# A change to a kernel

A Trainium2 kernel in raw Bass. Each change is traced through the code before it is run; then its result is given, and at the end why.

## The inputs

From the reference program:

~~~python
kernel_name = 'mk_gnn_preln_d4_gnn_r8_22ed6f'
~~~

The reference program's inputs, by name, type and shape:

~~~text
x: float32 [6250, 64]
src: int32 [200000]
dst: int32 [200000]
edge_attr_16: float32 [200000, 16]
edge_attr_8: float32 [200000, 8]
edge_weight: float32 [200000]
L0_gnn_W: float32 [3, 64, 64]
L0_gnn_b: float32 [3, 64]
L1_gnn_W1: float32 [64, 80]
L1_gnn_W2: float32 [64, 64]
L1_gnn_att_l: float32 [64]
L1_gnn_att_r: float32 [64]
L1_gnn_bias: float32 [64]
L1_gnn_ln_gamma: float32 [64]
L1_gnn_ln_beta: float32 [64]
L2_gnn_W1: float32 [136, 64]
L2_gnn_b1: float32 [64]
L2_gnn_W2: float32 [64, 64]
L2_gnn_b2: float32 [64]
L3_gnn_W: float32 [64, 64]
L3_gnn_attn_l: float32 [64]
L3_gnn_attn_r: float32 [64]
L3_gnn_bias: float32 [64]
~~~

## The kernel

This version passes the check below. Parts that the changes do not touch are left out, as marked.

~~~python
import math
from contextlib import ExitStack
import numpy as np
import concourse.bass as bass
from concourse import mybir
F32 = mybir.dt.float32
I32 = mybir.dt.int32
BF16 = mybir.dt.bfloat16
ALU = mybir.AluOpType
ACT = mybir.ActivationFunctionType
AX = mybir.AxisListType
P = 128
N_NODES = 6250
N_EDGES = 200000
D = 64
LAYERS = 3
D16, D8 = 16, 8
T = -(-N_NODES // P)
TP = -(-T // 4) * 4
# ... lines 20 to 25 stand in the diff
CA = 4
BODY_A = 8
NGR = KC // 2
NCH = NGR // BODY
NG = -(-(-(-N_EDGES // GE) + T - 1) // BODY) * BODY
PLACED = [2, 3, 5, 9, 15, 15]
TABLES_AT = 2
ACT_BINS = 28
NS = 2 * 1024
SCHED = 7
SCHED_A = 4
PAY = 32
NO_DST = 8192
W_AT, SRC_AT, DST_AT, E16_AT, E8_AT = 0, 1, 2, 3, 19
ROW = D + 1
NGA = KC // CA
NA = -(-(-(-N_EDGES // (CA * P)) + T - 1) // BODY_A) * BODY_A
ITER_A = NA // BODY_A
RING_A = 8
PEELED_A = 9
RING = 4
COLS = RING * 2 * BODY
ITER = NG // BODY
PASSES = 6
PIECE = BODY
AHEAD = 2
ON_CHIP = 5
ON_CHIP_E = 2
RING_E = 7
SLOTS = 6
TILES_C = 5
TILES_A_STEP = 4
STEPS_N = TP // 4
PAD_TILES = TP - T
NO_SCORE = -2.0 ** 60
BIG = 2.0 ** 100
START = 2.0 ** 90
MAX_NORM = 1.0 - 0.004
ATANH_MAX = math.atanh(MAX_NORM)
LN_EPS = 1e-5
assert RING_A * 2 * BODY * ROW <= COLS * ROW + 2 * TP * D + TP * ROW
assert STEPS_N % 2 == 1 and KC % (2 * BODY) == 0 and NCH % RING == 1
assert NCH * BODY_A == NGA and (NCH - PEELED_A) % RING_A == 0 and NA - NGA <= RING_A * BODY_A - 2 * BODY_A
assert P * SCHED_A >= NA + BODY_A and NGA < 512 and ITER_A == NCH + 6
assert NG - NGR <= RING * BODY - BODY and NG - NGR >= T - 1
assert max(PLACED) * 2 * SLAB <= 512 and sum(PLACED) * 2 * SLAB == KC and KC % (2 * SLAB) == 0
assert NS * P >= N_EDGES and P * SCHED >= NG + BODY and NCH == ITER - 3
C_ID, C_TRI, C_IOTA, C_ONE, C_BIN, C_GRP = 0, P, 2 * P, 3 * P, 4 * P, 4 * P + NB
C_GRP_A = C_GRP + SCHED
C_PAD = C_GRP_A + SCHED_A
C_MID = C_PAD + PAD_TILES
C_ROW = C_MID + NB
C_ALL = C_ROW + 1
B_GCN, B_BIAS, B_GAMMA, B_BETA, B_B1, B_B2, B_BIAS3 = 0, 3, 4, 5, 6, 7, 8
N_ROWS = 9
N_SMALL = 40
def need(eng, sem, value):
    if isinstance(value, int) and value <= 0:
        return
    eng.wait_ge(sem, value)
class Own:
    def __init__(self, eng, sem):
        self.eng, self.sem, self.n = eng, sem, 0
    def wait(self, back=0):
        need(self.eng, self.sem, self.n - back)
    def count(self, instruction):
        instruction.then_inc(self.sem, 1)
        self.n = self.n + 1
def build(nc, d, out):
    with ExitStack() as ctx:
        def sb(name, shape, dt=F32):
            return ctx.enter_context(nc.sbuf_tensor(name, shape, dt))
        def sem(name):
            return ctx.enter_context(nc.semaphore(name))
        X = sb("X", [P, TP, D])
        MASK_END = CA * NA
        EB_END = MASK_END + BODY * 2 * D8
        G_START = max(EB_END, 7 * KC - COLS * ROW)
        UZ_START = G_START + COLS * ROW
        Y_START = UZ_START + 2 * TP * D
# ... lines 106 to 123 left out
        SRC = sb("SRC", [P, KC + 2 * BODY], I32)
# ... lines 125 to 127 left out
        bucket, mask, signs, rank, dst_raw, pos, pos_hi = (area[:, i * KC:(i + 1) * KC] for i in range(7))
# ... lines 129 to 137 left out
        slab = y_flat[:, 0:2 * SLAB * PAY].rearrange("p (h s c) -> p h s c", h=2, c=PAY)
        slab_pos = sb("slab_pos", [P, 2, SLAB], I32)
# ... lines 140 to 194 left out
        EL = sb("EL", [P, 8, CA])
        words6 = sb("words6", [P, 8, 7])
        upper6 = words6[:, :, :].rearrange("p r k -> p (r k)").bitcast(BF16).rearrange("p (r k h) -> p r k h", k=7, h=2)
        both = sb("both", [P, 2, CA, 2])
        er4 = sb("er4", [P, TP, 4])
        er3 = sb("er3", [P, TP, 3], BF16)
        E8S = sb("E8S", [P, 8, P], BF16)
        small_ring = {n: sb("r_" + n, [P, 8]) for n in ("dm", "corr", "gm", "a1", "a2")}
        V = sb("V", [P, 4, 2, P])
        V_A = V[:, :, :, :].rearrange("p r s c -> p (r s c)").rearrange("p (r s c) -> p r s c", r=2, s=CA)
        RES = sb("RES", [P, LAG + NA + BODY_A])
        RESw = sb("RESw", [P, BODY_A + LAG])
        DLw = sb("DLw", [P, 2 * BODY])
        u_, w_, arg_ = (sb("e_" + n, [P, 8, CA]) for n in ("u", "w", "arg"))
        oh_flat = OH[:, :, :, :].rearrange("p q s c -> p (q s c)")
        H = oh_flat[:, 0:4 * 2 * D].rearrange("p (r s c) -> p r s c", s=2, c=D)
        RB = oh_flat[:, 8 * D:8 * D + 4 * 3 * ROW].bitcast(BF16).rearrange("p (r s k c) -> p r s k c", s=2, k=3, c=ROW)
        ZR = sb("ZR", [P, 4, 2, ROW])
        ZR_A = ZR[:, :, :, :].rearrange("p r s c -> p (r s c)").rearrange("p (r s c) -> p r s c", r=2, s=CA)
        v_flat = V[:, :, :, :].rearrange("p r s c -> p (r s c)")
        gid = v_flat[:, 0:NG]
        E8P = v_flat.bitcast(BF16).rearrange("p (g k c) -> p g k c", k=8, c=2 * D8)
        e8_flat = v_flat.bitcast(BF16).rearrange("p (g c) -> p g c", c=P)
        e8_rest = prod16
        we_f, we_rest = oh_flat[:, 0:P].rearrange("p (h c) -> p h c", h=2), oh_flat[:, P:2 * P]
        we_parts = oh_flat[:, 2 * P:4 * P].bitcast(BF16).rearrange("p (k c) -> p k c", c=P)
        we_low = oh_flat[:, 4 * P:4 * P + 2]
        E8T = sb("E8T", [P, 4, P], BF16)
        chosen = sb("chosen", [P, ON_CHIP])
        code = OHB[:, :, :, :].rearrange("p q s c -> p (q s c)")[:, 0:ON_CHIP * P]
        tile_rows = [t_.bitcast(BF16) if t_ is v_flat else t_ for t_ in
                     (OHT[:, :, :].rearrange("p r e -> p (r e)"), v_flat)]
        parts_e = [Z[:, :, :].rearrange("p t c -> p (t c)").bitcast(BF16)[:, 0:34 * 3 * D].rearrange("p (t k c) -> p t k c", k=3, c=D),
                   W[:, :].bitcast(BF16)[:, 0:(T - 34) * 3 * D].rearrange("p (t k c) -> p t k c", k=3, c=D)]
        chosen_e = chosen[:, 0:ON_CHIP_E]
        zr_flat = ZR[:, :, :, :].rearrange("p r s c -> p (r s c)").bitcast(BF16)
        oh_tail = oh_flat[:, 8 * D + 4 * 3 * ROW:8 * P * 2].bitcast(BF16)
        code_e = oh_tail[:, 0:ON_CHIP_E * P]
        odd_tiles = list(range(1, T, 2))
        even_tiles = list(range(0, T, 2))
        def tile_hot_e(t):
            r = t % RING_E
            if r < 4:
                return zr_flat[:, r * ON_CHIP_E * P:(r + 1) * ON_CHIP_E * P]
            return oh_tail[:, (r - 3) * ON_CHIP_E * P:(r - 2) * ON_CHIP_E * P]
        def table_part_e(t):
            return (parts_e[0][:, t, :, :] if t < 34 else parts_e[1][:, t - 34, :, :]).rearrange("p k c -> p (k c)")
        def tile_hot(t):
            at = t % SLOTS // 2 * (ON_CHIP * P)
            return tile_rows[t % 2][:, at:at + ON_CHIP * P]
        u_parts = U[:, :, :].rearrange("p t c -> p (t c)").bitcast(BF16).rearrange("p (k t c) -> p k t c", k=2, c=D)
        Z3 = [u_parts[:, 0, :, :], u_parts[:, 1, :, :],
              EAV[:, 0:TP * D // 2].bitcast(BF16).rearrange("p (t c) -> p t c", c=D)]
        bank = [ctx.enter_context(nc.psum_tensor(f"bank{i}", [P, 512], F32)) for i in range(8)]
        ps_x = [bank[0], bank[1]]
        ps_m = [bank[2], bank[7]]
        ps_e = [bank[3], bank[4]]
        ps_a = [bank[5], bank[6]]
        ps_tt = [bank[5], bank[0]]
        ps_ty = [bank[6], bank[1]]
        ps_code = [bank[4][:, c * P:(c + 1) * P] for c in range(4)] + [bank[1][:, 0:P]]
        ps_rows = [bank[2], bank[3], bank[7], bank[0]]
        ps_code_e, ps_rows_e = bank[1], bank[0]
        packed = nc.dram_tensor("packed", (P, NS, PAY), F32).ap()
        e8_items = nc.dram_tensor("e8_items", (P, NG * 2 * D8), F32).ap()
        packed_rows = packed.rearrange("p s c -> (p s) c")
        packed_groups = packed.rearrange("p (g s) c -> p g s c", s=2)
        packed_groups_a = packed.rearrange("p (g s) c -> p g s c", s=CA)
        table = nc.dram_tensor("table", (P * TP, ROW), F32).ap()
        sched_d = nc.dram_tensor("sched_d", (P * SCHED,), I32).ap()
        sched_ad = nc.dram_tensor("sched_ad", (P * SCHED_A,), I32).ap()
        s_const, s_w, s_x, s_dst = sem("s_const"), sem("s_w"), sem("s_x"), sem("s_dst")
        first_rows = sem("first_rows")
        s_gid, win_done = sem("s_gid"), sem("win_done")
        cleared, quads_made = sem("cleared"), sem("quads_made")
        e8_out = [sem("e8_out0"), sem("e8_out1")]
        e8_in, group_in, src_made, rows_here = sem("e8_in"), sem("group_in"), sem("src_made"), sem("rows_here")
        dve_done = sem("dve_done")
        counted, prefixes = sem("counted"), sem("prefixes")
        bucket_made, signs_summed = sem("bucket_made"), sem("signs_summed")
# ... lines 275 to 281 stand in the diff
        fn_arg, fn_res = sem("fn_arg"), sem("fn_res")
        mm_src, tr_ready = sem("mm_src"), sem("tr_ready")
        blocks_made = sem("blocks_made")
        ut_ready, y_ready, y_copied = sem("ut_ready"), sem("y_ready"), sem("y_copied")
        table_made, table_stored = sem("table_made"), sem("table_stored")
        idx_ready = [sem("idx_ready0"), sem("idx_ready1")]
        gathered = [[sem(f"gathered{h}_{q}") for q in range(BODY)] for h in (0, 1, 2)]
        taken_e, squared_e, tile_made_e, tile_ready_e = sem("taken_e"), sem("squared_e"), sem("tile_made_e"), sem("tile_ready_e")
        chosen_ready_e, code_spread_e, code_ready_e = sem("chosen_ready_e"), sem("code_spread_e"), sem("code_ready_e")
        tile_used_e = sem("tile_used_e")
        go = sem("go")
        oh_ready, el_ready, x_ready = sem("oh_ready"), sem("el_ready"), sem("x_ready")
        mt_ready, v_ready, of_edge = sem("mt_ready"), sem("v_ready"), sem("of_edge")
        a_done, b_done, e_done, h_done = sem("a_done"), sem("b_done"), sem("e_done"), sem("h_done")
        last_made, split_made = sem("last_made"), sem("split_made")
        rest_done, split_done = sem("rest_done"), sem("split_done")
        dm_done = sem("dm_done")
        shift_ready, arg_ready, p_ready = sem("shift_ready"), sem("arg_ready"), sem("p_ready")
        zr_ready, agg_ready, acc_done = sem("zr_ready"), sem("agg_ready"), sem("acc_done")
        oht_ready, pre_ready, r_ready = sem("oht_ready"), sem("pre_ready"), sem("r_ready")
        out_made, out_stored = sem("out_made"), sem("out_stored")
        chosen_ready, code_spread, code_ready = sem("chosen_ready"), sem("code_spread"), sem("code_ready")
        tile_ready, tile_used = sem("tile_ready"), sem("tile_used")
        taken = [sem(f"taken{k}") for k in range(3)]
        GCN, ATT, MLP = "gcn", "att", "mlp"
        PLAN = [(GCN, 0), (GCN, NG), (GCN, 2 * NG), (ATT, 0), (MLP, 0), (ATT, NA)]
        SLOPES = {3: 0.01, 5: 0.2}
        def n_items(n):
            return NA if PLAN[n][0] == ATT else NG
        ITEMS_BEFORE = [sum(n_items(m) for m in range(n)) for n in range(PASSES)]
        ROWS_BEFORE = [sum(NGA if PLAN[m][0] == ATT else NGR for m in range(n)) for n in range(PASSES + 1)]
        SHARED = {3: 0, 4: NA, 5: NA + NG}
        WINDOWS = {3: 0, 4: 2 * ITER_A + 1, 5: 2 * ITER_A + 1 + ITER}
        def fetched(n):
            return BODY - {GCN: ON_CHIP, MLP: ON_CHIP_E, ATT: 0}[PLAN[n][0]] // 2
        LANDS = [0, 0, 0, 1, 2, 1]
        def landed(n):
            return 32 * NCH * LANDS[:n].count(LANDS[n])
        def row_place(c):
            return (2, 0) if c == 0 else ((c - 1) // 2, (c - 1) % 2 * 3 * D)
        def steps(eng, body, lag, on_chip=False):
            for u in range(BODY):
                body(u, 0, on_chip)
            if on_chip:
                with nc.Fori(1, NCH, engines=[eng.engine], hint_back_edge=True) as i:
                    body(None, i, True)
            with nc.Fori(NCH if on_chip else 1, ITER, engines=[eng.engine], hint_back_edge=True) as i:
                body(None, i, False)
            for u in range(lag):
                body(u, ITER, False)
        TOP = T * 1024 + 1023
        def steps_a(eng, body, lag):
            for first in range(2):
                for u in range(BODY_A):
                    body(u, first)
            with nc.Fori(2, ITER_A, engines=[eng.engine], hint_back_edge=True) as i:
                body(None, i)
            for u in range(lag):
                body(u, ITER_A)
        class Tiles:
            def __init__(self, words, bits):
                self.words, self.bits = words, bits
            def __getitem__(self, at):
                return self.words[at] >> self.bits
        class Slots:
            def __init__(self, words):
                self.words = words
            def __getitem__(self, at):
                return self.words[at] & 63
        loads = [0]
        def values(eng, what, n, top):
            loads[0] += 1
            regs = [eng.alloc_register(f"v{loads[0]}_{j}") for j in range(n)]
            eng.load(regs, what)
            return [eng.snap(r, donate=True, min_val=0, max_val=top) for r in regs]
        def items_of(eng, i, back, top):
            return values(eng, sched[0:1, ds(i * BODY + (LAG - back), BODY + back)], BODY + back, top)
        def quads_of(eng, i):
            return values(eng, quads[0:1, ds(i * (BODY // 4), BODY // 4 + 1)], BODY // 4 + 1, NGR - 1)
        def need_rows(eng, n, quad, u, i):
            if u % 4 == 1 or (u == 0 and isinstance(i, int)):
                eng.wait_ge(rows_here, (quad[(u + 3) // 4] & 1023) + (ROWS_BEFORE[n] + 1))
        def ds(start, size):
            return slice(start, start + size) if isinstance(start, int) else bass.ds(start, size)
        block = ctx.enter_context(nc.Block())
        @block.sync
        def _(sp):
            sp.dma_start(const[:, :], d["constants"]).then_inc(s_const, 16)
            sp.dma_start(dst_raw, d["dst"]).then_inc(s_dst, 16)
            small_loads = [
                (rows[:, :, :], d["rows_b"]),
                (W1_1[:, :], d["w1_1"]), (att_l[:, :], d["att_l"]),
                (att3[:, :], d["att3"]),
            ]
            for h in range(2):
                at = slice(h * D, (h + 1) * D)
                small_loads += [
                    (W0T[at, :, :], d["w0t"]), (W0P[at, :, h, 0:D], d["w0t"]),
                    (W1_1s[:, h, :], d["w1_1"][:, 0:D]), (W3T[:, h, :], d["w3t"]),
                    (RW1[at, h, 0:D], d["w1_2t"]), (RW1[at, h, D + 1:D + 2], d["att_r"]),
                    (RW2[at, h, 0:D], d["w2_1"][0:D, :]), (RW2[at, h, D:2 * D], d["w2_1"][D:2 * D, :]),
                    (W2_2[at, h, :], d["w2_2"]), (RW3[at, h, 0:D], d["w3"]),
                ]
                for k in range(h * D8, P, 2 * D8):
                    small_loads.append((we_f[k:k + D8, h, :], d["w2_1"][2 * D:2 * D + D8, :]))
            sp.wait_ge(cleared, 1)
            for to, what in small_loads:
                sp.dma_start(to, what).then_inc(s_w, 16)
            sp.dma_start(gid, d["group_ids"]).then_inc(s_gid, 16)
            sp.dma_start(X[:, 0:T, :], d["x"]).then_inc(s_x, 16)
            sp.wait_ge(pos_made, 1)
            for h in range(2):
                sp.dma_start(slab[:, h, :, :], d["payload"][:, h * SLAB:(h + 1) * SLAB, :]).then_inc(slab_in[h], 16)
                sp.dma_start(slab_pos[:, h, :], pos[:, h * SLAB:(h + 1) * SLAB]).then_inc(slab_in[h], 16)
            for j in range(len(PLACED)):
                if j == TABLES_AT:
                    sp.wait_ge(sched_made, 2)
                    sp.dma_start(sched_d.rearrange("(p j) -> p j", p=P), sched_i[:, :]).then_inc(sched_stored, 16)
                    sp.wait_ge(sched_stored, 16)
                    sp.dma_start(sched[0:1, LAG:LAG + P * SCHED], sched_d.rearrange("(a n) -> a n", a=1)).then_inc(sched_loaded, 16)
                    sp.dma_start(sched_ad.rearrange("(p j) -> p j", p=P), sched_ai[:, :]).then_inc(sched_stored, 16)
                    sp.wait_ge(sched_stored, 32)
                    sp.dma_start(sched_a[0:1, LAG:LAG + P * SCHED_A], sched_ad.rearrange("(a n) -> a n", a=1)).then_inc(sched_loaded, 16)
# ... lines 405 to 411 stand in the diff
            for n in range(PASSES):
                sp.wait_ge(table_made, n + 1)
                sp.dma_start(table.rearrange("(p t) c -> p (t c)", p=P),
                             (Y if n else ACC)[:, :, :].rearrange("p t c -> p (t c)")).then_inc(table_stored, 16)
                def indices(i, h):
                    if n == 0:
                        sp.wait_ge(src_made, i + 1)
                    sp.dma_start(idx[:, h, :], SRC[:, ds(i * (2 * BODY) + BODY * h, BODY)]).then_inc(idx_ready[h], 16)
                def rows_of(i, last):
                    for h in range(2):
                        end = min(BODY // 2 * (h + 1), fetched(n))
                        for q in range(BODY // 2 * h, end):
                            if PLAN[n][0] == GCN and q == end - 1 and h == 1:
                                sp.wait_ge(gathered[LANDS[n]][q], i * 16 + (landed(n) // 2 + 16))
                                continue
                            sp.wait_ge(gathered[LANDS[n]][q], i * 32 + (landed(n) + 32))
                            if PLAN[n][0] != ATT or q % 2 == 1:
                                sp.sem_inc(rows_here, 1)
                        if not last:
                            indices(i + 1, h)
                    if PLAN[n][0] == GCN:
                        sp.wait_ge(taken[2], i + (n * NCH + 1))
                        sp.sem_inc(rows_here, 1)
                    for q in range(fetched(n), BODY):
                        if PLAN[n][0] == GCN:
                            sp.wait_ge(taken[q - fetched(n)], i + (n * NCH + 1))
                        else:
                            sp.wait_ge(taken_e, i + 1)
                        sp.sem_inc(rows_here, 1)
                for h in range(2):
                    indices(0, h)
                with sp.Fori(0, NCH - 1) as i:
                    rows_of(i, False)
                rows_of(NCH - 1, True)
            sp.wait_ge(out_made, 1)
            full = N_NODES // P
            sp.dma_start(out[0:full * P, :].rearrange("(t p) c -> p t c", p=P), X[:, 0:full, :]).then_inc(out_stored, 16)
            sp.dma_start(out[full * P:N_NODES, :], X[0:N_NODES - full * P, full, :]).then_inc(out_stored, 16)
# ... lines 450 to 463 stand in the diff
                pool.wait_ge(table_stored, 16 * (n + 1))
                def gathers(i, slot):
                    for h in range(2):
                        pool.wait_ge(idx_ready[h], i * 16 + 16 * (n * NCH + 1))
                        for q in range(BODY // 2 * h, min(BODY // 2 * (h + 1), fetched(n))):
                            if kind != ATT:
# ... lines 470 to 475 stand in the diff
                                pool.indirect_dma_start(
                                    out=(GA if kind == ATT else G)[:, slot * 2 * BODY + 2 * q + c, :], out_offset=None, in_=table,
                                    in_offset=bass.IndirectOffsetOnAxis(ap=idx[:, h, j:j + 1], axis=0),
                                ).then_inc(gathered[LANDS[n]][q], 16)
                if kind == ATT:
                    for c in range(PEELED_A):
                        gathers(c, c % RING_A)
                    with pool.Fori(0, (NCH - PEELED_A) // RING_A) as i:
                        for k in range(RING_A):
                            gathers(i * RING_A + (PEELED_A + k), (PEELED_A + k) % RING_A)
                    continue
                gathers(0, 0)
                with pool.Fori(0, NCH // RING) as i:
                    for k in range(RING):
                        gathers(i * RING + (k + 1), (k + 1) % RING)
        @block.vector
        def _(v):
            own = Own(v, dve_done)
            def upper(word):
                return word.bitcast(BF16)[:, 1:2]
            asked = [0]
            mm_asked = [0]
            def ask(instruction):
                instruction.then_inc(fn_arg, 1)
                asked[0] += 1
                v.wait_ge(fn_res, asked[0])
            def nodes(tile):
                return tile[:, :]
            def wide(tile):
                return tile[:, :].unsqueeze(2).to_broadcast([P, TP, D])
            def row_of(r):
                return rows[:, r, :].unsqueeze(1).to_broadcast([P, TP, D])
            A, R = small["arg"], small["res"]
            def reduce64(to, what):
                own.wait()
                own.count(v.tensor_reduce(to, what, AX.X, ALU.add))
            def tt(to, a, b, op):
                own.wait()
                own.count(v.tensor_tensor(to, a, b, op))
            def ts(to, a, s1, s2, op0, op1=ALU.bypass):
                own.wait()
                own.count(v.tensor_scalar(to, a, s1, s2, op0, op1))
            def stt(to, a, s, b, op0, op1):
                own.wait()
                own.count(v.scalar_tensor_tensor(to, a, s, b, op0, op1))
            def recip(to, a):
                own.wait()
                own.count(v.reciprocal(to, a))
            def move(to, a):
                return v.tensor_scalar(to, a, 1.0, None, ALU.mult)
            for w in (W0P[:, :, :, :], RW1[:, :, :], RW2[:, :, :], W2_2[:, :, :], RW3[:, :, :]):
                own.count(v.memset(w, 0.0))
            own.wait()
            v.memset(we_f, 0.0).then_inc(cleared, 1)
            v.wait_ge(s_const, 16)
            own.count(v.memset(X[:, T:TP, :], 0.0))
            own.count(v.memset(sched[:, :], 0))
            own.count(v.memset(sched_a[:, :], 0))
            own.count(v.memset(SRC[:, KC:], 0))
            own.count(v.memset(rank, 0.0))
            own.count(v.tensor_copy(iota_b[:, :], iota))
            own.count(v.tensor_copy(ident_b[:, :], ident))
            v.wait_ge(s_dst, 16)
            own.count(v.tensor_scalar(pos_hi, dst_raw, 7, None, ALU.logical_shift_right))
            own.wait()
            v.tensor_scalar(bucket, pos_hi, float(T), None, ALU.min).then_inc(bucket_made, 1)
            v.wait_ge(bucket_made, 1)
            low = NB - ACT_BINS
            at0 = own.n
            with v.Fori(0, low) as b:
                own.n = b + at0
                own.wait()
                own.count(v.tensor_scalar(mask, bucket, bins[:, bass.ds(b, 1)], 0.0, ALU.is_equal, ALU.add,
                                          accum_out=cnt[:, bass.ds(b, 1)]))
            own.n = at0 + low
            v.wait_ge(signs_summed, ACT_BINS + 1)
            tt(cnt[:, low:NB], sums[:, low:NB], sums[:, low - 1:NB - 1], ALU.subtract)
            ts(cnt[:, low:NB], cnt[:, low:NB], 0.5, None, ALU.mult)
            own.wait()
            v.tensor_copy(tot[:, :], cnt[:, :]).then_inc(counted, 1)
# ... lines 556 to 580 left out
            def item_words(ks, cum_of, bits, top, to):
                n_j = ks.shape[-1]
                by_tile = [P, n_j, T]
                before = before_flat[:, 0:n_j * T].rearrange("p (j t) -> p j t", t=T)
                f0, f1 = sched_f[:, 0, 0:n_j], sched_f[:, 1, 0:n_j]
                tt(before, cum_of[:, 0:T].unsqueeze(1).to_broadcast(by_tile), ks.unsqueeze(2).to_broadcast(by_tile), ALU.is_le)
                reduce64(f0, before)
                tt(before, before, extra[:, 0:T].unsqueeze(1).to_broadcast(by_tile), ALU.mult)
                reduce64(f1, before)
# ... lines 590 to 594 left out
            for j, units in enumerate(PLACED):
# ... lines 596 to 603 left out
                c0, c1 = c1, c1 + units * 2 * SLAB
# ... lines 605 to 628 left out
                with v.Fori(0, NB // 2) as b:
# ... lines 630 to 649 left out
            with v.Fori(0, T) as b:
# ... lines 651 to 744 left out
            def run_pass(n):
                kind, kb = PLAN[n]
# ... lines 747 to 763 left out
                def choose(i, made=None):
                    need(v, code_spread, i + n * (NCH + 1))
                    at = i * (2 * BODY) + (2 * BODY - ON_CHIP)
                    if n == 0:
                        v.wait_ge(src_made, made)
                    move(chosen[:, :], SRC[:, ds(at, ON_CHIP)]).then_inc(chosen_ready, 1)
# ... lines 770 to 776 left out
                def take_rows(i):
# ... lines 778 to 783 left out
                    at = ds((i & (RING - 1)) * (2 * BODY) + (2 * BODY - ON_CHIP), 1)
# ... lines 785 to 827 left out
                def add_up(g, r, t):
# ... lines 829 to 831 left out
                    if kind == GCN:
# ... lines 833 to 836 left out
                lag = {GCN: 1, MLP: 7}[kind]
                def step(u, i, t, cols, quad, on_chip):
# ... lines 839 to 843 left out
                    if kind == MLP:
# ... lines 845 to 891 left out
                def windows(i):
                    if kind == GCN:
# ... lines 894 to 896 left out
                    if not last:
                        if kind == MLP:
# ... lines 899 to 901 left out
                def body(u, i, on_chip):
                    for u in range(BODY) if u is None else [u]:
                        if u == 0:
# ... lines 905 to 907 left out
                            if kind != MLP:
# ... lines 909 to 912 left out
                if kind == GCN:
                    choose(0, 1)
                if kind == MLP:
                    choose_e(0)
                clear_sums()
                if n > 0:
# ... lines 919 to 927 left out
                    for lo, hi, on_chip in ((1, NCH, True), (NCH, ITER, False)):
                        with nc.Fori(lo, hi, engines=[v.engine], hint_back_edge=True) as i:
# ... lines 930 to 946 left out
                with v.Fori(1, NCH - AHEAD) as i:
# ... lines 948 to 953 left out
                for lo, hi, on_chip in ((NCH - AHEAD, NCH, True), (NCH, ITER - AHEAD, False)):
                    with v.Fori(lo, hi) as i:
# ... lines 956 to 960 left out
                with v.Fori(ITER - AHEAD, ITER) as i:
# ... lines 962 to 1339 left out
        def _(a):
# ... lines 1341 to 1413 left out
            def mlp_pass(n):
# ... lines 1415 to 1439 left out
                    a.dma_start(EB[:, :, :].rearrange("p g c -> p (g c)"),
                                e8_items[:, ds(i * (BODY * 2 * D8), BODY * 2 * D8)]).then_inc(e8_in, 16)
                def body(u, i, on_chip, last=False):
                    if u is None or u == 0:
                        body.quad = quads_of(a, i)
                    for u in range(BODY) if u is None else [u]:
                        if not isinstance(i, int) or 0 <= BODY * i + u - 1 < NG:
                            if u > 0:
                                need_rows(a, n, body.quad, u - 1, i)
                            transposed(i * BODY + (u - 1), (u - 1) % 8)
                        if u == 1 and not last:
                            load_e8(i + 1)
                        if on_chip:
                            if u < BODY - 1:
                                tiles(i, u + 1)
                            if u == BODY - 2:
                                codes(i + 1)
                            if u == BODY - 1:
                                tiles(i + 1, 0)
                a.wait_ge(quads_made, 1)
                for h in range(2):
                    a.wait_ge(e8_out[h], 16 * ITER)
                load_e8(0)
                codes(0)
                tiles(0, 0)
                for u in range(BODY):
                    body(u, 0, True)
                with nc.Fori(1, NCH, engines=[a.engine], hint_back_edge=True) as i:
                    body(None, i, True)
                with nc.Fori(NCH, ITER - 1, engines=[a.engine], hint_back_edge=True) as i:
                    body(None, i, False)
                for u in range(BODY):
                    body(u, ITER - 1, False, last=True)
                body(0, ITER, False, last=True)
            def code_made(n, i):
                a.wait_ge(code_spread, i + (n * (NCH + 1) + 1))
                need(a, tile_ready, i * T + n * NCH * T)
                a.activation(code[:, 0:4 * P], bank[4][:, :], ACT.Identity, bias=own_row)
                a.activation(code[:, 4 * P:5 * P], ps_code[4], ACT.Identity, bias=own_row).then_inc(code_ready, 1)
            def codes(n):
                code_made(n, 0)
                with a.Fori(1, NCH + 1) as i:
                    code_made(n, i)
            def second_pass():
                half = BODY_A // 2
                def fetch(j):
                    group = values(a, sched_a[0:1, ds(j * BODY_A + LAG, BODY_A)], BODY_A, T * 512 + 511)
                    for h in range(2):
                        a.wait_ge(unpacked, j * 2 + (2 * ITER + h))
                        for k in range(half):
                            a.dma_start(pack_buf[h][:, CA * k:CA * k + CA, :],
                                        packed_groups_a[:, bass.ds(group[h * half + k] & 511, 1), :, :].rearrange(
                                            "p a s c -> p (a s) c")).then_inc(pack_in[h], 16)
                a.wait_ge(table_made, 2)
                fetch(0)
                code_made(1, 0)
                for j in range(1, 5):
                    fetch(j)
                code_made(1, 1)
                with a.Fori(1, NCH) as i:
                    fetch(i + 4)
                    code_made(1, i + 1)
                for j in range(NCH + 4, ITER_A):
                    fetch(j)
            def first_pass():
                half = BODY // 2
                def fetch(j):
                    group = items_of(a, j, 0, TOP)
                    for h in range(2):
                        need(a, unpacked, j * 2 + h)
                        need(a, e8_out[h], j * 16)
                        for k in range(half):
                            a.dma_start(pack_buf[h][:, 2 * k:2 * k + 2, :],
                                        packed_groups[:, bass.ds(group[h * half + k] & 1023, 1), :, :].rearrange("p a s c -> p (a s) c")).then_inc(pack_in[h], 16)
                def store_e8(j):
                    for h in range(2):
                        a.wait_ge(pack_in[h], j * (16 * half) + 16 * half)
                        at = ds((j * 2 + h) * (half * 2 * D8), half * 2 * D8)
                        a.dma_start(e8_items[:, at].rearrange("p (s c) -> p s c", c=D8),
                                    pack_buf[h][:, :, E8_AT:E8_AT + D8]).then_inc(e8_out[h], 16)
# ... lines 1520 to 1527 stand in the diff
                for j in range(AHEAD + 1):
                    fetch_groups(j + 1) if j < AHEAD else None
                    store_e8(j)
                    if j < AHEAD:
                        fetch(j + 1)
                code_made(0, 0)
                def each(i, sources):
                    a.wait_ge(unpacked, (i + AHEAD) * 2 + 3)
                    if sources:
                        fetch_groups(i + AHEAD + 1)
                    fetch(i + AHEAD + 1)
                    code_made(0, i + 1)
                    store_e8(i + AHEAD + 1)
                each(0, True)
                with a.Fori(1, NCH - AHEAD - 1) as i:
                    each(i, True)
                with a.Fori(NCH - AHEAD - 1, NCH) as i:
                    each(i, False)
            a.wait_ge(s_const, 16)
            a.wait_ge(bucket_made, 1)
            for j in range(ACT_BINS + 1):
                b = NB - ACT_BINS - 1 + j
                need(a, signs_summed, j - 1)
                a.activation(signs[:, j % 2, :], bucket, ACT.Sign, scale=-1.0, bias=mids[:, b:b + 1],
                             accum_out=sums[:, b:b + 1]).then_inc(signs_summed, 1)
            serve(ACT.Sqrt, hb_small["r"][:, :], hb_small["arg"][:, :])
            serve(ACT.Tanh, hb_small["t"][:, :], hb_small["norm"][:, :])
            nodes_fn(ACT.Sqrt)
            nodes_fn(ACT.Sqrt)
            for layer in range(LAYERS):
                if layer:
                    node_product(layer, ROW, rows_evicted(Y, U), {}, ACT.Relu)
                    serve(ACT.Sqrt, res3[:, :, :], args3[:, :, :])
                else:
                    node_product(0, ROW, rows_evicted(ACC, Z), {})
                    nodes_fn(ACT.Sqrt)
                nodes_fn(ACT.Tanh)
                nodes_fn(ACT.Sqrt)
                nodes_fn(ACT.Ln)
                if layer == 1:
                    second_pass()
                elif layer:
                    codes(layer)
                else:
                    a.wait_ge(sched_loaded, 32)
                    first_pass()
            serve(ACT.Sqrt, res3[:, 0:2, :], args3[:, 0:2, :])
            nodes_fn(ACT.Tanh)
            node_transposes(3, ACT.Relu)
            att_pass(3)
            nodes_fn(ACT.Sqrt)
            node_transposes(4, ACT.Relu)
            mlp_pass(4)
            node_transposes(5, ACT.Copy)
            node_transposes(6, ACT.Relu)
            att_pass(5)
        @block.tensor
        def _(pe):
            pe.wait_ge(s_const, 16)
            pe.wait_ge(counted, 1)
            pe.matmul(ps_x[0][:, 0:NB], tri, cnt[:, :], start=True, stop=True)
            pe.matmul(ps_x[0][:, NB:2 * NB], ones, cnt[:, :], start=True, stop=True).then_inc(prefixes, 1)
            pe.wait_ge(s_w, 16 * N_SMALL)
            pe.matmul(ps_x[1][:, 0:1], W1_1s[:, :, :].rearrange("p h c -> p (h c)"), att_l[:, :], start=True, stop=True)
            pe.matmul(ps_x[1][:, 8:8 + D16], att_l[:, :].to_broadcast([D, P]), W1_1[:, D:D + D16], start=True, stop=True)
            pe.matmul(ps_x[1][:, 32:34], W3T[:, :, :].rearrange("p h c -> p (h c)"), att3[:, :], start=True,
                      stop=True).then_inc(w_small, 1)
            def node_product(m, weight, n, source=U):
                def transposed(i, b):
                    need(pe, ut_ready, STEPS_N * m + i - 1)
                    for k in range(2):
                        pair = source[:, 4 * i + 2 * k:4 * i + 2 * k + 2, :].rearrange("p t c -> p (t c)")
                        o = pe.matmul(ps_tt[b][:, k * P:(k + 1) * P], pair, ident, start=True, stop=True)
                    o.then_inc(tr_ready, 1)
                def products(i, b):
                    pe.wait_ge(ut_ready, STEPS_N * m + i + 1)
                    need(pe, y_copied, STEPS_N * m + i - 1)
                    for k in range(2):
                        o = pe.matmul(ps_ty[b][:, 2 * k * n:2 * (k + 1) * n], ut[:, b, k * P:(k + 1) * P], weight,
                                      start=True, stop=True)
# ... lines 1608 to 1619 left out
            def gcn_pass(n):
                def spread(i):
                    pe.wait_ge(chosen_ready, i + (n * (NCH + 1) + 1))
                    need(pe, code_ready, i + n * (NCH + 1))
                    for c in range(ON_CHIP):
# ... lines 1625 to 1627 left out
                def rows_from_table(i, u):
# ... lines 1629 to 1631 left out
                    for tile in range(u * TILES_C, min((u + 1) * TILES_C, T)):
                        pe.wait_ge(tile_ready, i * T + (n * NCH * T + tile + 1))
                        for c in range(ON_CHIP):
# ... lines 1635 to 1800 left out
def kernel(x, src, dst, edge_attr_16, edge_attr_8, edge_weight, L0_gnn_W, L0_gnn_b, L1_gnn_W1, L1_gnn_W2,
# ... lines 1802 to 1810 left out
    payload = np.zeros((P * KC, PAY), np.int32)
    payload[N_EDGES:, DST_AT] = NO_DST
    payload[N_EDGES:, SRC_AT] = T * P + np.arange(P * KC - N_EDGES) % (PAD_TILES * P)
# ... lines 1814 to 1821 left out
    arrays = {
        "constants": constants(),
        "group_ids": np.broadcast_to(np.arange(NG, dtype=np.float32), (P, NG)),
        "payload": payload.view(np.float32).reshape(P, KC, PAY),
        "dst": payload[:, DST_AT].reshape(P, KC),
# ... lines 1827 to 1835 left out
    d = {k: nc.dram_tensor("in_" + k, v.shape, mybir.dt.from_np(v.dtype), kind="ExternalInput").ap() for k, v in arrays.items()}
    out = nc.dram_tensor("out", (N_NODES, D), F32, kind="ExternalOutput").ap()
# ... lines 1838 to 1840 left out
~~~

## The check

Each version is built for the chip and then run in the instruction-level simulator with its race detector on. The run must end, and the outputs must be finite and agree with the reference within bounds. A version can fail by a data race, a semaphore race, a deadlock, NaN or inf, wrong values, a read of memory that it has not written, or a refusal by the build. The simulator fills memory that was never written with NaN and refuses most reads of bytes that still belong to an earlier tile.

## Change 1, to the kernel above

~~~diff
--- before.py
+++ after.py
@@ -20,6 +20,7 @@
 NB = T + 1
 KC = -(-N_EDGES // (P * 32)) * 32
 SLAB = 16
+LANES = 4
 GE = 2 * P
 BODY = 16
 LAG = 8
@@ -275,7 +276,7 @@
         sched_made, sched_stored, sched_loaded = sem("sched_made"), sem("sched_stored"), sem("sched_loaded")
         pos_made = sem("pos_made")
         slab_in = [sem("slab_in0"), sem("slab_in1")]
-        scattered = [sem("scattered0"), sem("scattered1")]
+        scattered = [sem(f"scattered{lane}") for lane in range(LANES)]
         pack_in = [sem("pack_in0"), sem("pack_in1")]
         unpacked = sem("unpacked")
         w_small = sem("w_small")
@@ -405,7 +406,8 @@
                 sp.wait_ge(pos_made, j + 1)
                 with sp.Fori(max(sum(PLACED[:j]), 1), sum(PLACED[:j + 1])) as i:
                     for h in range(2):
-                        sp.wait_ge(scattered[h], i * (16 * SLAB))
+                        for lane in range(LANES):
+                            sp.wait_ge(scattered[lane], i * (32 * SLAB // LANES) + 16 * SLAB // LANES * (h - 1))
                         at = i * (2 * SLAB) + h * SLAB
                         sp.dma_start(slab[:, h, :, :], d["payload"][:, bass.ds(at, SLAB), :]).then_inc(slab_in[h], 16)
                         sp.dma_start(slab_pos[:, h, :], pos[:, bass.ds(at, SLAB)]).then_inc(slab_in[h], 16)
@@ -450,14 +452,20 @@
             sp.wait_ge(out_stored, 32)
         @block.gpsimd
         def _(pool):
-            with pool.Fori(0, KC // (2 * SLAB)) as i:
+            def scatters(i):
                 for h in range(2):
                     pool.wait_ge(slab_in[h], i * 32 + 32)
                     pool.sem_inc(go, 1)
                     for c in range(SLAB):
+                        lane = c % LANES
+                        need(pool, scattered[lane], i * (2 * SLAB // LANES * 16) + (SLAB // LANES * h + c // LANES) * 16)
+                        pool.sem_inc(go, 1)
                         pool.indirect_dma_start(
                             out=packed_rows, out_offset=bass.IndirectOffsetOnAxis(ap=slab_pos[:, h, c:c + 1], axis=0),
-                            in_=slab[:, h, c, :], in_offset=None).then_inc(scattered[h], 16)
+                            in_=slab[:, h, c, :], in_offset=None).then_inc(scattered[c % LANES], 16)
+            scatters(0)
+            with pool.Fori(1, KC // (2 * SLAB)) as i:
+                scatters(i)
             for n, (kind, kb) in enumerate(PLAN):
                 used, before_n, each, late = {GCN: (agg_ready, ITEMS_BEFORE[n], 1, 0), ATT: (zr_ready, kb, 1, 0),
                                               MLP: (h_done, kb, 3, 2)}[kind]
@@ -470,6 +478,11 @@
                                 need(pool, used, i * (BODY * each) + ((before_n + q - BODY + 1) * each - late))
                             elif q % 2 == 0:
                                 need(pool, used, i * BODY_A + (before_n + q // 2 - 2 * BODY_A + 1))
+                            before = q - 2 if q >= 2 else q - 2 + fetched(n)
+                            alone = kind == GCN and ON_CHIP % 2 == 1 and before == fetched(n) - 1
+                            each_chunk = 16 if alone else 32
+                            need(pool, gathered[LANDS[n]][before],
+                                 i * each_chunk + (landed(n) * each_chunk // 32 + (each_chunk if q >= 2 else 0)))
                             pool.sem_inc(go, 1)
                             for c in range(1 if kind == GCN and q == fetched(n) - 1 else 2):
                                 j = 2 * q - BODY * h + c
@@ -1520,8 +1533,8 @@
                 def fetch_groups(j):
                     need(a, src_made, j)
                     a.dma_start(group_rows, packed[:, ds(j * (2 * BODY), 2 * BODY), :]).then_inc(group_in, 16)
-                for h in range(2):
-                    a.wait_ge(scattered[h], KC // (2 * SLAB) * 16 * SLAB)
+                for h in range(LANES):
+                    a.wait_ge(scattered[h], KC // LANES * 16)
                 fetch_groups(0)
                 a.wait_ge(first_rows, 1)
                 fetch(0)
~~~

### Trace

1. Hunks, in order.
- `LANES = 4`: a new constant.
- `scattered`: two semaphores become four, one per lane.
- Sync engine, slab refill: one wait on `scattered[h]` becomes four waits, one per lane, with new values. It guards `slab[:, h]` and `slab_pos[:, h]`.
- Gpsimd, scatter loop: becomes `scatters(i)`, peeled once. Each scatter waits on its lane, does an extra `sem_inc(go, 1)` and increments `scattered[c % LANES]`.
- Gpsimd, gathers: an extra `need` on `gathered[LANDS[n]][before]` ahead of each `q`.
- Scalar engine, `first_pass`: the final wait covers four lanes at `KC // LANES * 16`.

2. Constants. 200000/4096 rounds up to 49, so `KC` = 1568, `NGR` = 784 and `NCH` = 49. `KC // (2 * SLAB)` = 49 scatter trips, and `sum(PLACED)` = 49. `SLAB // LANES` = 4, so each lane gets 4 scatters per half and 8 per trip. Listing the `sem(...)` calls gives about 137 names with the two new ones, under the 256 on the core, of which some are reserved.

3. Lane wait on gpsimd: `need(pool, scattered[lane], i * (2 * SLAB // LANES * 16) + (SLAB // LANES * h + c // LANES) * 16)`. The factor on `i` is 8*16 = 128.
- Trip 0, h=0, c=0..3: value 0, an int, skipped. c=4: 16, one earlier scatter on lane 0. c=15: 48, three on lane 3.
- Trip 0, h=1, c=0: 64, four earlier. c=15: 112.
- Trip 1, h=0, c=0: 128, eight earlier.
- Trip 48, h=1, c=15: 6144+112 = 6256, and 48*8+7 = 391 scatters is 6256.

Each value equals everything issued earlier on that lane. So a lane holds one scatter in flight, and no wait is for its own instruction. Peeling keeps trip 0 on ints, so `need` drops the zero.

4. Could a lane's count be met by a mixture of DMAs? The Trainium skill warns, on its DMA page, that two DMAs in flight on one semaphore can fill a count before the first has landed, and that only the full 16 proves landing. Here the second DMA on a lane is issued only after the first reached its full 16, so every multiple of 16 names a definite set of landed scatters.

5. Sync refill: `i * (32 * SLAB // LANES) + 16 * SLAB // LANES * (h - 1)`. Precedence gives 512//4 = 128 per trip and 256//4 = 64 times (h-1).
- i=1, h=0: 64 on each lane, so all four per lane of trip 0, half 0, have finished. That is exactly the readers of `slab[:, 0]` and `slab_pos[:, 0]`.
- i=1, h=1: 128, trip 0 complete.
- i=25, h=0: 3136 = 196 scatters; 24*8+4 = 196.
- i=48, h=1: 6144 = 384 scatters, trips 0..47 complete.

For h=0 the half-1 scatters of the same trip may already be running on those lanes. They can only start after their lane reached 64, by step 3, so they cannot supply the 64. All four lanes are awaited, so no reader of the half escapes.

6. Does the scatter handshake cycle? Gpsimd trip 1, h=0 needs `slab_in[0]` at 64, which needs sync past 64 on each lane, which trip 0, h=0 supplies alone. Trip 1, h=1 needs sync past 128, supplied by trip 0, h=1. Nothing there depends on a later scatter. The `pos_made` and `sched_made` waits in the sync loop are unchanged.

7. End of scatters: `a.wait_ge(scattered[h], KC // LANES * 16)` is 392*16 = 6272, and each lane receives 49*8 = 392 increments of 16. This covers lanes 0..3 before `fetch_groups(0)` reads `packed`, so the DRAM read stays ordered after every scatter. Does an unseen line still wait on `scattered` at an old value such as 12544? Such a line is not printed, and no verdict is built on one.

8. Gathers. `fetched` is 16-2 = 14 for GCN, 15 for MLP and 16 for ATT. `before` for q=0 and 1 is 12 and 13 (GCN), 13 and 14 (MLP), 14 and 15 (ATT). Each was issued in the previous chunk; for q≥2 it is q-2 of the same chunk, issued earlier on the same queue. No wait names a gather still to be issued.

9. Gather values, GCN. Only q=13 issues one DMA per chunk, by `1 if kind == GCN and q == fetched(n) - 1 else 2`. `alone` is true when `before` = 13, which happens only for q=1, and then the step is 16.
- n=0, chunk 0: q=0, 1 value 0, skipped; q=2 waits `gathered[0][0]` at 32, two DMAs of 16. q=13 waits on 11 at 32.
- n=0, chunk 1: q=0 waits on 12 at 32; q=1 waits on 13 at 16. Both match chunk 0.
- n=0, chunk 48: q=1 waits at 768, 48 chunks of 16.
- n=1, chunk 0: `landed` = 1568. q=0 waits at 1568; q=1 at 1568*16//32 = 784, equal to 49*16. q=2 waits at 1600, pass 0 plus this chunk.
- n=2, chunk 0: q=1 waits at 3136*16//32 = 1568 = 98*16.

The sync side counts q=13 alike, `i * 16 + (landed(n) // 2 + 16)`.

10. Gather values, other passes. n=3 (ATT, bank 1) starts at 0, two DMAs per q: chunk 0 q=0, 1 skipped, q=2 at 32; chunk 1 q=0 waits on 14 at 32. Peeled chunks 0..8 give ints, the loop gives 9..48. n=4 (MLP, bank 2) starts at 0, `alone` false; chunk 1 q=1 waits on 14 at 32, the two DMAs of q=14. n=5 has `landed(5)` = 1568 for bank 1: chunk 0 q=0 waits on 14 at 1568, pass 3's total. No count exceeds what is issued.

11. Can a gather wait close a loop with `used`, `idx_ready` or `rows_here`? It waits for a DMA already issued, whose indices and slot were granted at issue. It delays later gathers only; consumers of older rows do not need them. Two DMAs of one q share a semaphore, but the value demands both in full. The next use of that q is itself behind lane waits, so counts do not mix.

12. The extra `sem_inc(go, 1)`: no printed line waits on `go`. The total rises by 1568 to about 6000, below the 12544 that `scattered` reached earlier. Slots, PSUM and operands are untouched. Names `before`, `alone` and `each_chunk` are fresh; the tuple's `each` is not overwritten.

13. Weighing. The change throttles software-generated DMAs to four scatter lanes and two gather lanes, and each wait value agrees with its increments. Riskiest is the refill of `slab[:, 0]` while half 1 is scattering; `16 * SLAB // LANES * (h - 1)` with the per-lane serialisation closes it. What remains is unseen waits on `scattered` and the register cost of the added expressions, on which the Trainium skill does not say. The forecast is a pass.

Verdict before the run: it passes the check (chance of passing: 89 in 100).

### Result

The version passed the check.

## Why change 1 passed

A near version failed with a semaphore race:

~~~text
SemaphoreRace: Pool (I-924) waits for semaphore $126 scattered0 >= 16, which can be met by Pool (I-908) (incremented it to 16) and also by Pool (I-917) (incremented it to 64): on hardware the wait may pass after either.
~~~

From that version to this one (the hunks that bear on the fault; 2 others are left out):

~~~diff
--- before.py
+++ after.py
@@ -276,5 +277,5 @@
         pos_made = sem("pos_made")
         slab_in = [sem("slab_in0"), sem("slab_in1")]
-        scattered = [sem("scattered0"), sem("scattered1")]
+        scattered = [sem(f"scattered{lane}") for lane in range(LANES)]
         pack_in = [sem("pack_in0"), sem("pack_in1")]
         unpacked = sem("unpacked")
@@ -406,5 +407,6 @@
                 with sp.Fori(max(sum(PLACED[:j]), 1), sum(PLACED[:j + 1])) as i:
                     for h in range(2):
-                        sp.wait_ge(scattered[h], i * (16 * SLAB))
+                        for lane in range(LANES):
+                            sp.wait_ge(scattered[lane], i * (32 * SLAB // LANES) + 16 * SLAB // LANES * (h - 1))
                         at = i * (2 * SLAB) + h * SLAB
                         sp.dma_start(slab[:, h, :, :], d["payload"][:, bass.ds(at, SLAB), :]).then_inc(slab_in[h], 16)
@@ -451,14 +453,18 @@
         @block.gpsimd
         def _(pool):
-            with pool.Fori(0, KC // (2 * SLAB)) as i:
+            def scatters(i):
                 for h in range(2):
                     pool.wait_ge(slab_in[h], i * 32 + 32)
                     pool.sem_inc(go, 1)
                     for c in range(SLAB):
-                        if c > 3:
-                            pool.wait_ge(scattered[h], i * (16 * SLAB) + 16 * (c - 3))
+                        lane = c % LANES
+                        need(pool, scattered[lane], i * (2 * SLAB // LANES * 16) + (SLAB // LANES * h + c // LANES) * 16)
+                        pool.sem_inc(go, 1)
                         pool.indirect_dma_start(
                             out=packed_rows, out_offset=bass.IndirectOffsetOnAxis(ap=slab_pos[:, h, c:c + 1], axis=0),
-                            in_=slab[:, h, c, :], in_offset=None).then_inc(scattered[h], 16)
+                            in_=slab[:, h, c, :], in_offset=None).then_inc(scattered[c % LANES], 16)
+            scatters(0)
+            with pool.Fori(1, KC // (2 * SLAB)) as i:
+                scatters(i)
             for n, (kind, kb) in enumerate(PLAN):
                 used, before_n, each, late = {GCN: (agg_ready, ITEMS_BEFORE[n], 1, 0), ATT: (zr_ready, kb, 1, 0),
~~~

The place most easily broken is the slot of scatters on gpsimd: several DMAs in flight, with a wait for a part of them.

The near version had `pool.wait_ge(scattered[h], i * (16 * SLAB) + 16 * (c - 3))`, so up to four scatters of one half were in flight on the one semaphore `scattered[h]`. At c=4 the wait asked for 16, meant as scatter 0. Any of scatters 0..3 may land first. The message says just this: I-924 waits for `scattered0 >= 16`, which I-908 (to 16) or I-917 (to 64) can meet. Likely these are scatters 0 and 3 of the first trip.

The rule: a wait value must be reachable only by one definite set of increments. The message shows it; the Trainium skill's DMA page says the same of two DMAs in flight on one semaphore.

Now `.then_inc(scattered[c % LANES], 16)` gives four lanes, and `need(pool, scattered[lane], ...)` demands everything already issued on that lane. At i=1, h=0, c=4 it asks 144 = 9 × 16, after nine scatters. One is in flight per lane.

The refill then waits on every lane: 64 at i=1, h=0, four scatters each, which is all 16 of that half. Half 1 cannot supply that count, since its first scatter on a lane itself waits for 64.

The starting kernel had no partial wait: its refill asked for whole halves.

On a chip. No chip run of this version is shown, and a pass in the simulator leaves that open.

The trace in hindsight. The forecast was right. Steps 3 and 4 decided it: each lane wait equals all earlier increments of that lane (6256 = 391 × 16 at the last scatter), so no mixture can meet it. Step 5 carried that to the refill.

Step 7 left open an unseen wait on `scattered` at an old value, and step 13 the register cost of the added expressions; both rested on unprinted matter. The pass settles that neither stops the build or the simulated run. Steps 8 to 11, on the gathers, recount correctly: the near version's run does not test them separately.

To carry over. When a change limits the DMAs in flight by waiting for part of them, check that every increment a wait does not count is ordered after that wait or after the increments it counts; otherwise give each in-flight slot its own semaphore.
